# A change to a kernel

A Trainium2 kernel in raw Bass. Each change is traced through the code before it is run; then its result is given, and at the end why.

## The inputs

From the reference program:

~~~python
kernel_name = 'mk_seq_preln_d2_jaxref_r8_95cc84'
~~~

The reference program's inputs, by name, type and shape:

~~~text
L0_attn_X_embed: float32 [8, 512, 128]
L0_attn_Wq: float32 [128, 128]
L0_attn_bq: float32 [128]
L0_attn_Wk: float32 [128, 128]
L0_attn_bk: float32 [128]
L0_attn_Wv: float32 [128, 128]
L0_attn_bv: float32 [128]
L0_ffn_wqkv: float32 [2, 128, 1536]
L0_ffn_q_scale: float32 [2, 64]
L0_ffn_k_scale: float32 [2, 64]
L0_ffn_wo: float32 [2, 512, 128]
L0_ffn_ln_g: float32 [2, 128]
L0_ffn_ln_b: float32 [2, 128]
L0_ffn_w1: float32 [2, 128, 682]
L0_ffn_b1: float32 [2, 682]
L0_ffn_w2: float32 [2, 341, 128]
L0_ffn_b2: float32 [2, 128]
L1_attn_Wq: float32 [128, 128]
L1_attn_Wk: float32 [128, 128]
L1_attn_Wv: float32 [128, 128]
L1_attn_Wo: float32 [128, 128]
L1_ffn_gate_w: float32 [128, 8]
L1_ffn_w_gate: float32 [8, 128, 256]
L1_ffn_w_up: float32 [8, 128, 256]
L1_ffn_w_down: float32 [8, 256, 128]
L1_ffn_ws_gate: float32 [128, 256]
L1_ffn_ws_up: float32 [128, 256]
L1_ffn_ws_down: float32 [256, 128]
~~~

## The kernel

This version passes the check below. Parts that the changes do not touch are left out, as marked.

~~~python
from contextlib import ExitStack
import numpy as np
import concourse.bass as bass
from concourse import mybir
from concourse.alu_op_type import AluOpType as ALU
ACT = mybir.ActivationFunctionType
AX = mybir.AxisListType
F32 = mybir.dt.float32
BF16 = mybir.dt.bfloat16
U32 = mybir.dt.uint32
P = 128
SEQS, T = 8, 512
NT = T // P
LAYERS = 2
HEADS, DH = 8, 64
WINDOW = 64
NW = T // WINDOW
INNER = HEADS * DH
NP = INNER // P
HID = 341
HC, HT = 3, 114
CH, CD = 16, 8
RH = 8
EXPERTS, MH = 8, 256
ALL = EXPERTS + 1
SLOTS = 3
NEG = -(2.0 ** 100)
EPS = 1e-5
ROWS_QK, ROWS_ALL = 96, 128
def layer_steps(l):
    names = ["qk0", "v01", "qk1", "v23", "qk2", "qk3"] + [f"{n}{m}" for n in ("tn", "sm") for m in range(NT)] + \
        ["pt0", "pt1", "pv0", "pt2", "pv1", "pt3", "pv2", "pv3", "wo", "mean", "var", "hn", "w10", "w11", "w12", "w2"]
    return [f"{n}.{l}" for n in names]
FRONT = ["ln", "xn", "tp", "qkv", "scores", "x1", "xn2", "tp2"] + layer_steps(0) + layer_steps(1) + ["out"]
MAX_STEPS, EXP_STEPS = 6, 3
BACK = ["ln", "xn", "tp", "qkv", "parts"] + [
    f"{n}.{r}" for r in range(2) for n in
    ["pack"] + [f"max{i}" for i in range(MAX_STEPS)] + ["maxT", "mrow"] + [f"s0{i}" for i in range(EXP_STEPS)] +
    ["pv0"] + [f"s1{i}" for i in range(EXP_STEPS)] + ["pv1"]
] + ["turn", "otp", "wo", "xn2", "tp2", "route"] + [
    name for e in range(ALL) for name in [f"moe{e}"] + [f"dn{e - 1}"] * (e > 0)
] + [f"dn{ALL - 1}", "out"]
ORDER = ("BBBBFFFBFFFBFFFFFBFBBBBBBBFFFBFBBFBBBBFFFBBFFBFBFFBFBFFBFBFBBFFFBFBFFFBFBFFBFFBFBFFBFBFFBFBFBFBFBFBF"
         "FBBBFBFFBBBBFFBBFBFBFBBBFBFBFBFFF")
MAX_FILLS = [(0, [0, 1, 2, 3]), (0, [4, 5, 6, 7])] + [(1, [h, h + 1]) for h in range(0, RH, 2)] + \
    [(t, [h]) for t in (2, 3) for h in range(RH)]
EXP_FILLS = [f for a in (0, 2) for f in ([(a, 0)], [(a + 1, 0)], [(a, 1), (a, 3)], [(a + 1, 1), (a + 1, 3)],
                                         [(a, 2), (a + 1, 2)])]
def exp_places():
    out = {}
    for n, fill in enumerate(EXP_FILLS):
        at = 0
        for hd, kk in fill:
            out[(hd, kk)] = (n, at)
            at += T - kk * P
    return out
EXP_AT = exp_places()
class Half:
    def __init__(self, program):
        self.program = program
        self.step = next(program, None)
    def run(self, step):
        if self.step == step:
            self.step = next(self.program, None)
def run_alone(half, steps):
    for step in steps:
        half.run(step)
    assert half.step is None, half.step
def run_halves(engine, front, back):
    run_alone(Half(front(0)), FRONT)
    with engine.Fori(0, SEQS - 1) as t:
        halves = {"F": Half(front(t + 1)), "B": Half(back(t))}
        steps = {"F": iter(FRONT), "B": iter(BACK)}
        for half in ORDER:
            halves[half].run(next(steps[half]))
        for half in "FB":
            assert next(steps[half], None) is None and halves[half].step is None, halves[half].step
    run_alone(Half(back(SEQS - 1, last=True)), BACK)
class Signal:
    def __init__(self, nc, ctx, name, per, unit=1):
        self.sem, self.name, self.per, self.unit = ctx.enter_context(nc.semaphore(name)), name, per, unit
    def at(self, s, k):
        assert 1 <= k <= self.per, (self.name, k)
        return (s * self.per + k) * self.unit
class Chain(Signal):
    def start(self):
        self.k = 0
    def one(self):
        self.k += 1
        return 1
    def now(self, s):
        return self.at(s, self.k)
def finish(chain):
    assert chain.k == chain.per, f"{chain.name} {chain.k} != {chain.per}"
def program(nc, io, out):
    ctx = ExitStack()
    with ctx:
        def sb(name, shape, dt=F32):
            return ctx.enter_context(nc.sbuf_tensor(name, shape, dt))
        def sig(name, per, unit=1):
            return Signal(nc, ctx, name, per, unit)
        def chain(name, per):
            return Chain(nc, ctx, name, per)
# ... lines 104 to 118 left out
        cw = sb("cw", [P, 4, P])
# ... lines 120 to 127 left out
        consts = sb("consts", [P, 2])
# ... lines 129 to 141 left out
        kt = sb("kt", [P, NP, WINDOW + T])
        v = sb("v", [P, NT, INNER])
        v2 = sb("v2", [P, NT, INNER])
        small = sb("small", [P, 176])
        x2 = sb("x2", [P, NT, P])
        axt = qt[:, 0, :]
        aqt, akt = qt[:, 1, :], qt[:, 2, :]
# ... lines 149 to 153 left out
        qk = work1[:, :].rearrange("p (a b) -> p a b", a=NT)
        part = [work2[:, 1024 * i:1024 * (i + 1)] for i in range(2)]
        sq = [work2[:, 2048 + 1024 * i:3072 + 1024 * i] for i in range(2)]
        ss = small[:, 16:80].rearrange("p (a b) -> p a b", a=NT)
        rn = small[:, 80:144].rearrange("p (a b) -> p a b", a=NT)
        pr = work1[:, :].rearrange("p (m a c b) -> p m a c b", m=NT, a=2, b=P)
        pt = work2[:, :].rearrange("p (m a c b) -> p m a c b", m=NT, a=2, b=P)
        pmax = small[:, 144:176].rearrange("p (m b) -> p m b", m=NT)
        pbias = sb("pbias", [P, NT, HEADS])
        psum_ = sb("psums", [P, NT, HEADS])
        prec = sb("prec", [P, NT, HEADS])
        hg = work1[0:HT, 0:HC * T].rearrange("p (a b) -> p a b", a=HC)
        gel = [work1[0:HT, HC * T + i * T:HC * T + (i + 1) * T] for i in range(2)]
        dc, dsq, drs = (work1[:, (5 + i) * T:(6 + i) * T] for i in range(3))
# ... lines 168 to 174 left out
        brs = sb("brs", [P, 2, NT])
        bxt = sb("bxt", [P, T])
        x3 = sb("x3", [P, NT, P])
        pq = sb("pq", [P, RH, T], BF16)
        pk = sb("pk", [P, RH, T], BF16)
        va = sb("va", [P, NT, CH, 32])
        ctmp = sb("ctmp", [P, 4, T])
        big = sb("big", [P, 10, T])
        cmax = sb("cmax", [P, 2, RH, NT])
        mrow = sb("mrow", [RH * NT, 3, P], BF16)
        mrem = sb("mrem", [RH * NT, 2, P])
        outb = x3
        qkf, qkr = ctmp[:, 0:2, :], ctmp[:, 2:4, :]
        oc = ctmp
        parts = big[:, 0:3, :].bitcast(BF16).rearrange("p a (b c) -> p a b c", b=2)
        on = bxn
        ont = bxt
        crec = sb("crec", [P, CH])
# ... lines 193 to 198 left out
        fpair = [ctx.enter_context(nc.psum_tensor(f"ps{2 * i}", [P, 2, T], F32))[:, :, :] for i in range(2)]
        fb = [fpair[i // 2][:, i % 2, :] for i in range(4)]
        bb = [ctx.enter_context(nc.psum_tensor(f"ps{i}", [P, T], F32))[:, :] for i in range(4, 8)]
        scr = nc.dram_tensor("scr_parts", [3, 2, CH, CD, T], BF16).ap()
        scrm = nc.dram_tensor("scr_max", [3, RH * NT, P], BF16).ap()
        loaded = ctx.enter_context(nc.semaphore("constants_loaded"))
        ready_v = ctx.enter_context(nc.semaphore("vector_constants_ready"))
        ready_p = ctx.enter_context(nc.semaphore("gpsimd_constants_ready"))
        x3_free = ctx.enter_context(nc.semaphore("x3_free"))
# ... lines 208 to 212 left out
        l_v = sig("l_v_evacuated", LAYERS * 4)
        l_sq, l_rq, l_ss = sig("l_squares", LAYERS * 8), sig("l_q_products", LAYERS * 4), sig("l_square_sums", LAYERS * 4)
        l_rot, l_add = sig("l_rotary_products", LAYERS * 4), sig("l_rotary_sum", LAYERS * 4)
        l_ssc, l_rn, l_kn = sig("l_norms_guarded", LAYERS * 4), sig("l_inverse_norms", LAYERS * 4), sig("l_k_normalised", LAYERS * 4)
        l_v2 = sig("l_v_shifted", LAYERS * 2, 16)
        l_tq, l_tk = sig("l_q_turned", LAYERS * 4), sig("l_k_turned", LAYERS * 4)
        l_qt, l_kt = sig("l_qt", LAYERS * 4), sig("l_kt", LAYERS * 4)
# ... lines 220 to 222 left out
        l_pv, l_ot = sig("l_pv", LAYERS * 8), sig("l_ot", LAYERS * 4)
        l_wo, l_h1 = sig("l_wo", LAYERS), sig("l_h1", LAYERS)
        l_mean, l_dc, l_dsq, l_var = sig("l_mean", LAYERS), sig("l_centred", LAYERS), sig("l_centred_sq", LAYERS), sig("l_var", LAYERS)
        l_ve = sig("l_var_guarded", LAYERS)
        l_drs, l_dn, l_hn = sig("l_rstd", LAYERS), sig("l_dn", LAYERS), sig("l_hn", LAYERS)
        l_g, l_a, l_gelu, l_hg = sig("l_g", LAYERS * 3), sig("l_a", LAYERS * 3), sig("l_gelu", LAYERS * 3), sig("l_hg", LAYERS * 3)
        l_w2, l_h2 = sig("l_w2", LAYERS), sig("l_h2", LAYERS)
        f_ft, f_x2 = sig("f_out_turned", 1), sig("f_x2", 1)
        fv, fp = chain("front_vector", 6 + 4 * LAYERS), chain("front_gpsimd", 2)
        b_stats, b_rstd, b_xn, b_tp, b_xt = (sig(n, 2) for n in ("b_stats", "b_rstd", "b_xn", "b_turned", "b_xt"))
        c_qkv, c_qkf, c_v = sig("c_qkv", 3), sig("c_qkf", 2), sig("c_v", 1)
        c_parts, c_saved = sig("c_parts", 1), sig("c_parts_saved", 1, 16)
        c_packed = sig("c_packed", 2 * 18, 16)
        c_s1, c_m = sig("c_max_scores", 2 * 22), sig("c_row_max", 2 * 22)
        c_mt, c_mr = sig("c_max_turned", 2), sig("c_max_parts", 2)
        c_msaved, c_mpacked = sig("c_max_saved", 2, 16), sig("c_max_packed", 2, 16)
        c_s2, c_e = sig("c_scores", 4 * 10), sig("c_exp", 4 * 10)
        c_pv, c_oc = sig("c_pv", 4), sig("c_oc", 4)
        c_ot, c_on = sig("c_out_turned", 4), sig("c_out_norm", 4)
# ... lines 242 to 246 left out
        bv, bp = chain("back_vector", 30), chain("back_gpsimd", 2)
# ... lines 248 to 257 left out
        def _(pe):
# ... lines 259 to 261 left out
            def mm(o, a, b, start=True, stop=True):
                return nc.tensor.matmul(o, a, b, start=start, stop=stop, skip_group_check=True)
            def turn_tiles(bank, src):
                for tt in range(NT):
                    i = nc.tensor.transpose(bank[:, tt * P:(tt + 1) * P], src(tt), ident[:, :])
                return i
# ... lines 268 to 287 left out
                    def project_qk(m):
                        for j in (1, 0):
                            mm(fb[2 * (m % 2) + j], hs[:, m * P:(m + 1) * P],
                               wqkv[:, l, j * INNER:(j + 1) * INNER]).then_inc(l_qk.sem, 1)
                    def project_v(m, bank):
                        mm(fb[bank], hs[:, m * P:(m + 1) * P], wqkv[:, l, 2 * INNER:3 * INNER]).then_inc(l_vp.sem, 1)
# ... lines 294 to 346 left out
                    def turn_probs(m):
                        pe.wait_ge(l_pn.sem, l_pn.at(s, 4 * l + m + 1))
                        for a in range(2):
                            turn_tiles(fb[2 * min(m, 1) + a], lambda c: pr[:, m, a, c, :]).then_inc(l_pt.sem, 1)
# ... lines 351 to 415 left out
            def back(s, last=False):
# ... lines 417 to 421 left out
                mm(bb[1], cw[:, 0, :], bxt[:, :]).then_inc(c_qkv.sem, 1)
                mm(bb[2], cw[:, 1, :], bxt[:, :]).then_inc(c_qkv.sem, 1)
                for tt in range(NT):
                    i = mm(bb[3][:, tt * P:(tt + 1) * P], bxt[:, tt * P:(tt + 1) * P], cw[:, 2, :])
                i.then_inc(c_qkv.sem, 1)
                for r in range(2):
                    for n, (t, heads) in enumerate(MAX_FILLS):
                        if n % 4 == 0:
                            yield f"max{n // 4}.{r}"
                        if n == 0:
                            pe.wait_ge(c_packed.sem, c_packed.at(s, 18 * (r + 1)))
                            if r == 0:
                                pe.wait_ge(c_qkf.sem, c_qkf.at(s, 2))
                                pe.wait_ge(c_v.sem, c_v.at(s, 1))
# ... lines 436 to 439 left out
                            pe.wait_ge(c_m.sem, c_m.at(s, 22 * r + n - 3))
                        for j, hd in enumerate(heads):
                            at, cols = j * (t + 1) * P, (t + 1) * P
                            mm(bb[n % 4][:, at:at + cols], pq[0:ROWS_QK, hd, t * P:(t + 1) * P], pk[0:ROWS_QK, hd, 0:cols],
                               stop=False)
                            i = mm(bb[n % 4][:, at + t * P:at + cols], identb[:, :], causal_qk, start=False)
                        i.then_inc(c_s1.sem, 1)
# ... lines 447 to 450 left out
                    def scores(g, n):
                        k = 10 * (2 * r + g) + n
                        if n == 0 and g == 0:
                            pe.wait_ge(c_mr.sem, c_mr.at(s, r + 1))
                            pe.wait_ge(c_mpacked.sem, c_mpacked.at(s, r + 1))
                        if k % 20 >= 3:
                            pe.wait_ge(c_e.sem, c_e.at(s, k - 2))
                        bank = bb[k % 20 % 3]
                        at = 0
                        for hd, kk in EXP_FILLS[n]:
                            hh = 4 * g + hd
                            cols = T - kk * P
                            mm(bank[:, at:at + cols], pk[:, hh, kk * P:(kk + 1) * P], pq[:, hh, kk * P:T], stop=False)
                            i = mm(bank[:, at:at + P], identb[:, :], causal_kq, start=False)
                            at += cols
                        i.then_inc(c_s2.sem, 1)
                    for g in range(2):
                        for n in range(len(EXP_FILLS)):
# ... lines 469 to 505 left out
                def down(e):
                    pe.wait_ge(m_hid.sem, m_hid.at(s, 2 * e + 2))
                    if e == 0:
                        pe.wait_ge(r_m.sem, r_m.at(s, 1))
                    else:
                        pe.wait_ge(m_sum.sem, m_sum.at(s, e))
                    for tt in range(NT):
                        for c in range(2):
                            i = mm(bb[3][:, tt * P:(tt + 1) * P], hid[e % 2][:, c, tt * P:(tt + 1) * P],
                                   mw[:, e % SLOTS, 2 * MH + c * P:2 * MH + (c + 1) * P], start=(c == 0), stop=(c == 1))
                    i.then_inc(m_d.sem, 1)
# ... lines 517 to 534 left out
        def _(act):
            def front(s):
# ... lines 537 to 553 left out
                for l in range(LAYERS):
                    def squares(m):
                        act.wait_ge(l_qk.sem, l_qk.at(s, 8 * l + 2 * m + 1))
                        if m >= 2:
                            act.wait_ge(l_ss.sem, l_ss.at(s, 4 * l + m - 1))
                        nc.scalar.activation(sq[m % 2][:, INNER:2 * INNER], fb[2 * (m % 2) + 1], ACT.Square).then_inc(l_sq.sem, 1)
                        act.wait_ge(l_rq.sem, l_rq.at(s, 4 * l + m + 1))
                        nc.scalar.activation(sq[m % 2][:, 0:INNER], fb[2 * (m % 2)], ACT.Square).then_inc(l_sq.sem, 1)
                    def keep_v(m, bank):
                        act.wait_ge(l_vp.sem, l_vp.at(s, 4 * l + m + 1))
                        nc.scalar.copy(v[:, m, :], fb[bank][:, :]).then_inc(l_v.sem, 1)
# ... lines 565 to 593 left out
                    def keep_turned(m):
                        act.wait_ge(l_pt.sem, l_pt.at(s, 8 * l + 2 * m + 2))
                        nc.scalar.copy(pt[:, m, 1, :, :].rearrange("p a b -> p (a b)"), fb[2 * min(m, 1) + 1][:, :]).then_inc(l_pta.sem, 1)
                    def keep_out(m):
                        act.wait_ge(l_pv.sem, l_pv.at(s, 8 * l + 2 * m + 2))
                        nc.scalar.copy(qt[:, :, m * P:(m + 1) * P],
                                       fb[m % 2][:, :].rearrange("p (a b) -> p a b", b=P)).then_inc(l_ot.sem, 1)
# ... lines 601 to 618 left out
                    nc.scalar.activation(dsq, dc, ACT.Square).then_inc(l_dsq.sem, 1)
                    yield f"var.{l}"
                    act.wait_ge(l_var.sem, l_var.at(s, l + 1))
                    nc.scalar.activation(drs, fb[2][:, :], ACT.Identity, bias=consts[:, 0:1]).then_inc(l_ve.sem, 1)
                    yield f"hn.{l}"
                    act.wait_ge(l_dn.sem, l_dn.at(s, l + 1))
                    nc.scalar.activation(hn, dc, ACT.Identity, bias=lnb[:, l:l + 1], scale=lng[:, l:l + 1]).then_inc(l_hn.sem, 1)
                    for c in range(HC):
                        yield f"w1{c}.{l}"
# ... lines 628 to 632 left out
            def back(s, last=False):
                yield "tp"
                act.wait_ge(b_tp.sem, b_tp.at(s, 1))
                nc.scalar.copy(bxt[:, :], bb[0][:, :]).then_inc(b_xt.sem, 1)
                yield "qkv"
                act.wait_ge(c_qkv.sem, c_qkv.at(s, 1))
                nc.scalar.activation(qkf[:, 0, :], bb[1][:, :], ACT.Copy, scale=float(CD) ** -0.5).then_inc(c_qkf.sem, 1)
                act.wait_ge(c_qkv.sem, c_qkv.at(s, 2))
                nc.scalar.copy(qkf[:, 1, :], bb[2][:, :]).then_inc(c_qkf.sem, 1)
                for r in range(2):
                    for g in range(2):
                        gg = 2 * r + g
                        for n in range(len(EXP_FILLS)):
                            if n % 4 == 0:
                                yield f"s{g}{n // 4}.{r}"
                            if n == 0 and gg:
                                act.wait_ge(c_pv.sem, c_pv.at(s, gg))
                            k = 10 * gg + n
                            act.wait_ge(c_s2.sem, c_s2.at(s, k + 1))
                            nc.scalar.activation(big[:, n, :], bb[k % 20 % 3][:, :], ACT.Exp).then_inc(c_e.sem, 1)
                        yield f"pv{g}.{r}"
                        act.wait_ge(c_pv.sem, c_pv.at(s, gg + 1))
                        nc.scalar.copy(oc[:, gg, :], bb[3][:, :]).then_inc(c_oc.sem, 1)
                yield "otp"
                act.wait_ge(c_ont.sem, c_ont.at(s, 1))
                nc.scalar.copy(ont[:, :], bb[0][:, :]).then_inc(c_onx.sem, 1)
                yield "tp2"
                act.wait_ge(b_tp.sem, b_tp.at(s, 2))
                nc.scalar.copy(bxt[:, :], bb[2][:, :]).then_inc(b_xt.sem, 1)
                yield "route"
                act.wait_ge(r_m.sem, r_m.at(s, 1))
                nc.scalar.activation(rt[:, 1, :, :], rt[:, 0, :, :], ACT.Exp).then_inc(r_e.sem, 1)
                for e in range(ALL):
                    yield f"moe{e}"
                    for c in range(2):
                        n = 4 * e + 2 * c
                        act.wait_ge(m_g.sem, m_g.at(s, 2 * e + c + 1))
                        if e >= 2:
                            act.wait_ge(m_hid.sem, m_hid.at(s, 2 * e - 3 + c))
                        elif e == 0 and c == 0:
                            act.wait_ge(c_pv.sem, c_pv.at(s, 4))
                        nc.scalar.activation(silu[e % 2][:, c, :], bb[n % 3][:, :], ACT.Silu).then_inc(m_silu.sem, 1)
            run_halves(act, front, back)
        @block.vector
        def _(dve):
# ... lines 678 to 688 left out
            cp(maskb[:, :], maskf)
            cp(identb[:, :], ident[:, :])
            nc.vector.memset(consts[:, 0:1], EPS)
            nc.vector.memset(consts[:, 1:2], -0.5).then_inc(ready_v, 1)
            dve.wait_ge(ready_v, 1)
            dve.wait_ge(ready_p, 2)
            def moments(s, k, src, st, mv, stats, order):
                for tt in range(NT):
                    i = nc.vector.bn_stats(st[:, tt, :], src[:, tt, :])
                i.then_inc(order.sem, order.one())
                dve.wait_ge(order.sem, order.now(s))
                nc.vector.memset(pause[:, :], 0.0)
                for tt in range(NT):
                    i = nc.vector.bn_aggr(mv[:, tt, :], st[:, tt, :])
                i.then_inc(stats.sem, 1)
                dve.wait_ge(stats.sem, stats.at(s, k))
            def normalise(s, k, src, xn, mv, rs, rstd, out_sig):
                dve.wait_ge(rstd.sem, rstd.at(s, k))
                for tt in range(NT):
                    i = ts(xn[:, tt, :], src[:, tt, :], mv[:, tt, 0:1], rs[:, 1, tt:tt + 1], ALU.subtract, ALU.mult)
                i.then_inc(out_sig.sem, 1)
            def front(s):
# ... lines 711 to 741 left out
                for l in range(LAYERS):
                    def rotary(m):
                        for j in range(2):
                            if j == 0:
                                dve.wait_ge(l_qk.sem, l_qk.at(s, 8 * l + 2 * m + 2))
                            else:
                                dve.wait_ge(l_sq.sem, l_sq.at(s, 8 * l + 2 * m + 1))
                            if j == 0 and m >= 2:
                                dve.wait_ge(l_add.sem, l_add.at(s, 4 * l + m - 1))
                            q4 = fb[2 * (m % 2) + j].rearrange("p (a z c) -> p a z c", z=2, c=32)
                            p4 = part[m % 2][:, j * INNER:(j + 1) * INNER].rearrange("p (a z c) -> p a z c", z=2, c=32)
                            t4 = sinT[:, l, m, j, :].rearrange("p (z c) -> p z c", z=2)
                            tt_(p4, q4[:, :, ::-1, :], t4.unsqueeze(1).broadcast_to([P, HEADS, 2, 32]), ALU.mult)
                            tt_(qk[:, m, j * INNER:(j + 1) * INNER].rearrange("p (a c) -> p a c", c=DH),
                                fb[2 * (m % 2) + j].rearrange("p (a c) -> p a c", c=DH),
                                cosT[:, l, m, j, :].unsqueeze(1).broadcast_to([P, HEADS, DH]),
                                ALU.mult).then_inc((l_rot if j else l_rq).sem, 1)
                    def square_sums(m):
                        dve.wait_ge(l_sq.sem, l_sq.at(s, 8 * l + 2 * m + 2))
                        nc.vector.tensor_reduce(ss[:, m, :], sq[m % 2].rearrange("p (a b) -> p a b", b=DH), AX.X, ALU.add).then_inc(l_ss.sem, 1)
                        dve.wait_ge(l_ss.sem, l_ss.at(s, 4 * l + m + 1))
                        ts(ss[:, m, :], ss[:, m, :], 1e-24, None, ALU.max).then_inc(l_ssc.sem, 1)
                    for m in range(NT):
                        yield f"qk{m}.{l}"
                        rotary(m)
# ... lines 767 to 772 left out
                    def reciprocals(m):
                        dve.wait_ge(l_exp.sem, l_exp.at(s, 4 * l + m + 1))
                        nc.vector.reciprocal(prec[:, m, :], psum_[:, m, :]).then_inc(l_rec.sem, 1)
# ... lines 776 to 786 left out
                    def keep_turned(m):
                        dve.wait_ge(l_pt.sem, l_pt.at(s, 8 * l + 2 * m + 1))
                        cp(pt[:, m, 0, :, :].rearrange("p a b -> p (a b)"), fb[2 * min(m, 1)][:, :]).then_inc(l_ptv.sem, 1)
# ... lines 790 to 825 left out
            def back(s, last=False):
# ... lines 827 to 831 left out
                normalise(s, 1, x2, bxn, bmv, brs, b_rstd, b_xn)
                yield "parts"
                dve.wait_ge(c_qkf.sem, c_qkf.at(s, 2))
                cp(parts[:, 0, :, :], qkf).then_inc(bv.sem, bv.one())
                dve.wait_ge(bv.sem, bv.now(s))
                tt_(qkr, qkf, parts[:, 0, :, :], ALU.subtract).then_inc(bv.sem, bv.one())
                dve.wait_ge(bv.sem, bv.now(s))
                cp(parts[:, 1, :, :], qkr).then_inc(bv.sem, bv.one())
                dve.wait_ge(bv.sem, bv.now(s))
                tt_(parts[:, 2, :, :], qkr, parts[:, 1, :, :], ALU.subtract).then_inc(c_parts.sem, 1)
                dve.wait_ge(c_qkv.sem, c_qkv.at(s, 3))
                cp(va[:, :, :, 0:CD], bb[3][:, :].rearrange("p (a b c) -> p a b c", a=NT, c=CD)).then_inc(c_v.sem, 1)
                for r in range(2):
                    for n, (t, heads) in enumerate(MAX_FILLS):
# ... lines 846 to 921 left out
                def add_expert(e):
                    dve.wait_ge(m_d.sem, m_d.at(s, e + 1))
                    if e:
                        dve.wait_ge(m_sum.sem, m_sum.at(s, e))
                    if e == EXPERTS:
                        tt_(outb[:, :, :], bb[3][:, :].rearrange("p (a b) -> p a b", a=NT), outb[:, :, :], ALU.add).then_inc(m_sum.sem, 1)
                        return
                    for tt in range(NT):
                        i = stt(out=outb[:, tt, :], in0=bb[3][:, tt * P:(tt + 1) * P], scalar=gate[:, tt, e:e + 1],
                                in1=outb[:, tt, :], op0=ALU.mult, op1=ALU.add)
                    i.then_inc(m_sum.sem, 1)
# ... lines 933 to 949 left out
        def _(pool):
# ... lines 951 to 953 left out
            nc.gpsimd.memset(va[:, :, :, CD + 1:32], 0.0)
            nc.gpsimd.memset(va[:, :, :, CD:CD + 1], 1.0)
            nc.gpsimd.memset(mean_w[:, :], 1.0 / P)
            nc.gpsimd.memset(pq[:, :, :], 0.0)
            nc.gpsimd.memset(pk[:, :, :], 0.0).then_inc(ready_p, 1)
            pool.wait_ge(ready_p, 1)
            nc.gpsimd.memset(pk[96:99, :, :], 1.0).then_inc(ready_p, 1)
            def with_constant(out, x, k, op):
                return nc.gpsimd.tensor_tensor(out, x, consts[:, k:k + 1].broadcast_to([x.shape[0], x.shape[1]]), op)
            def inverse_root(out, x):
                return with_constant(out, x, 1, ALU.pow)
            def rstd(s, k, stats, mv, rs, order, done):
                pool.wait_ge(stats.sem, stats.at(s, k))
                with_constant(rs[:, 0, :], mv[:, :, 1], 0, ALU.add).then_inc(order.sem, order.one())
                pool.wait_ge(order.sem, order.now(s))
                inverse_root(rs[:, 1, :], rs[:, 0, :]).then_inc(done.sem, 1)
            def front(s):
# ... lines 971 to 975 left out
                for l in range(LAYERS):
                    def rotary_sum(m):
                        pool.wait_ge(l_rot.sem, l_rot.at(s, 4 * l + m + 1))
                        nc.gpsimd.tensor_tensor(qk[:, m, :], qk[:, m, :], part[m % 2], ALU.add).then_inc(l_add.sem, 1)
                    def inverse_norms(m):
                        pool.wait_ge(l_ssc.sem, l_ssc.at(s, 4 * l + m + 1))
                        inverse_root(rn[:, m, :], ss[:, m, :]).then_inc(l_rn.sem, 1)
                    def normalise_k(m):
                        pool.wait_ge(l_add.sem, l_add.at(s, 4 * l + m + 1))
                        pool.wait_ge(l_rn.sem, l_rn.at(s, 4 * l + m + 1))
                        k3 = qk[:, m, INNER:2 * INNER].rearrange("p (a b) -> p a b", b=DH)
                        nc.gpsimd.tensor_tensor(k3, k3, rn[:, m, HEADS:2 * HEADS].unsqueeze(2).broadcast_to([P, HEADS, DH]),
                                                ALU.mult).then_inc(l_kn.sem, 1)
                    for m in range(NT):
                        yield f"qk{m}.{l}"
                        rotary_sum(m)
                        if m:
                            normalise_k(m - 1)
                        inverse_norms(m)
                    yield f"tn0.{l}"
                    normalise_k(3)
                    def normalise_probs(m):
                        pool.wait_ge(l_rec.sem, l_rec.at(s, 4 * l + m + 1))
                        p3 = pr[:, m, :, :, :].rearrange("p a c b -> p (a c) b")
                        nc.gpsimd.tensor_tensor(p3, p3, prec[:, m, :].unsqueeze(2).broadcast_to([P, HEADS, P]), ALU.mult).then_inc(l_pn.sem, 1)
                    for m in range(1, NT):
                        yield f"sm{m}.{l}"
                        normalise_probs(m - 1)
                    yield f"pt1.{l}"
                    normalise_probs(3)
                    yield f"var.{l}"
                    pool.wait_ge(l_ve.sem, l_ve.at(s, l + 1))
                    inverse_root(drs, drs).then_inc(l_drs.sem, 1)
                finish(fp)
            def back(s, last=False):
                bp.start()
                yield "ln"
                rstd(s, 1, b_stats, bmv, brs, bp, b_rstd)
                yield "wo"
                rstd(s, 2, b_stats, bmv, brs, bp, b_rstd)
                finish(bp)
            run_halves(pool, front, back)
        @block.sync
        def _(sp):
# ... lines 1020 to 1022 left out
            def front(s):
                yield "ln"
                if not isinstance(s, int) or s:
                    sp.wait_ge(a_x1.sem, a_x1.at(s - 1, 1))
                sp.dma_start(xin[:, :, :], io["x"][bass.ds(s, 1), :, :].rearrange("o (a p) e -> p (o a) e", p=P)).then_inc(s_x.sem, 16)
                for l in range(LAYERS):
                    yield f"v23.{l}"
                    sp.wait_ge(l_v.sem, l_v.at(s, 4 * l + 4))
                    sp.dma_start(v2[64:128, :, :], v[0:64, :, :]).then_inc(l_v2.sem, 16)
                    sp.dma_start(v2[0:64, 1:NT, :], v[64:128, 0:NT - 1, :]).then_inc(l_v2.sem, 16)
            def load_expert(e):
                sp.dma_start(mw[:, e % SLOTS, :], io["experts"][e, :, :]).then_inc(s_mw[e % SLOTS].sem, 16)
            for e in range(SLOTS):
                load_expert(e)
            def back(s, last=False):
                yield "parts"
                sp.wait_ge(c_parts.sem, c_parts.at(s, 1))
                sp.dma_start(scr.rearrange("k j h d t -> (h d) k j t"), parts).then_inc(c_saved.sem, 16)
                for r in range(2):
                    yield f"pack.{r}"
                    sp.wait_ge(c_saved.sem, c_saved.at(s, 1))
                    if r:
                        sp.wait_ge(c_s2.sem, c_s2.at(s, 20))
                    hs_ = slice(r * RH, (r + 1) * RH)
                    for b in range(9):
                        for j, dst, k in ((0, pq, b // 3), (1, pk, b % 3)):
                            sp.dma_start(dst[CD * b:CD * (b + 1), :, :],
                                                            scr[k, j, hs_, :, :].rearrange("h d t -> d h t")).then_inc(c_packed.sem, 16)
                    yield f"mrow.{r}"
                    sp.wait_ge(c_mr.sem, c_mr.at(s, r + 1))
                    sp.dma_start(scrm.rearrange("k a b -> a k b"), mrow[:, :, :]).then_inc(c_msaved.sem, 16)
                    sp.wait_ge(c_msaved.sem, c_msaved.at(s, r + 1))
                    sp.dma_start(pq[96:99, :, :], scrm.rearrange("k (a c) b -> k a (c b)", a=RH)).then_inc(c_mpacked.sem, 16)
                for e in range(1, ALL):
                    yield f"dn{e - 1}"
                    sp.wait_ge(m_d.sem, m_d.at(s, e))
                    if e + SLOTS - 1 < ALL or not last:
                        load_expert((e - 1 + SLOTS) % ALL)
                yield f"dn{ALL - 1}"
                if not last:
                    sp.wait_ge(m_d.sem, m_d.at(s, ALL))
                    load_expert(SLOTS - 1)
                sp.wait_ge(m_sum.sem, m_sum.at(s, ALL))
                sp.dma_start(out[bass.ds(s, 1), :, :].rearrange("o (a p) e -> p (o a) e", p=P), outb[:, :, :]).then_inc(x3_free, 16)
# ... lines 1067 to 1075 left out
    scale = np.concatenate([base.astype(np.float64)[None, :] ** power[:, None]] * 2, -1)
# ... lines 1077 to 1082 left out
def masks():
    i, j = np.arange(P)[:, None] % WINDOW, np.arange(P)[None, :]
    keep = np.where(j < WINDOW, i <= j, j - WINDOW <= i)
    first = keep & ((np.arange(P)[:, None] >= WINDOW) | (j >= WINDOW))
    q, k = np.arange(P)[:, None], np.arange(P)[None, :]
    kept = np.concatenate([first] * 4 + [keep] * 4 + [k <= q, q <= k], 1)
    return np.where(kept, 0.0, NEG).astype(np.float32)
def kernel(**inputs):
# ... lines 1091 to 1096 left out
    gate = np.concatenate([a["L1_ffn_w_gate"], a["L1_ffn_ws_gate"][None]])
    up = np.concatenate([a["L1_ffn_w_up"], a["L1_ffn_ws_up"][None]])
    down = np.concatenate([a["L1_ffn_w_down"], a["L1_ffn_ws_down"][None]])
    arrays = {
        "x": a["L0_attn_X_embed"],
        "aw": np.stack([a["L0_attn_W" + n].T for n in "qkv"], 1),
        "ab": np.stack([a["L0_attn_b" + n] for n in "qkv"], 1),
# ... lines 1104 to 1110 left out
        "ln_g": a["L0_ffn_ln_g"].T,
        "ln_b": a["L0_ffn_ln_b"].T,
        "qk_scale": np.stack([a["L0_ffn_q_scale"], a["L0_ffn_k_scale"]], 1),
        "cw": np.stack([a["L1_attn_W" + n].T for n in "qkvo"], 1),
        "gate_w": a["L1_ffn_gate_w"],
        "experts": np.concatenate([gate, up, down.reshape(ALL, 2, P, P).transpose(0, 2, 1, 3).reshape(ALL, P, MH)], 2),
        "ident": np.eye(P, dtype=np.float32),
# ... lines 1118 to 1123 left out
    io = {k: nc.dram_tensor(f"in_{k}", x.shape, mybir.dt.from_np(x.dtype), kind="ExternalInput").ap() for k, x in arrays.items()}
    out = nc.dram_tensor("out", (SEQS, T, P), F32, kind="ExternalOutput").ap()
# ... lines 1126 to 1129 left out
~~~

## The check

Each version is built for the chip and then run in the instruction-level simulator with its race detector on. The run must end, and the outputs must be finite and agree with the reference within bounds. A version can fail by a data race, a semaphore race, a deadlock, NaN or inf, wrong values, a read of memory that it has not written, or a refusal by the build. The simulator fills memory that was never written with NaN and refuses most reads of bytes that still belong to an earlier tile.

## Change 1, to the kernel above

~~~diff
--- before.py
+++ after.py
@@ -28,20 +28,20 @@
 EPS = 1e-5
 ROWS_QK, ROWS_ALL = 96, 128
 def layer_steps(l):
-    names = ["qk0", "v01", "qk1", "v23", "qk2", "qk3"] + [f"{n}{m}" for n in ("tn", "sm") for m in range(NT)] + \
+    names = ["qk0", "v01", "qk1", "v23", "qk2", "qk3"] + [f"{n}{m}" for n in ("tn", "iq", "sm") for m in range(NT)] + \
         ["pt0", "pt1", "pv0", "pt2", "pv1", "pt3", "pv2", "pv3", "wo", "mean", "var", "hn", "w10", "w11", "w12", "w2"]
     return [f"{n}.{l}" for n in names]
 FRONT = ["ln", "xn", "tp", "qkv", "scores", "x1", "xn2", "tp2"] + layer_steps(0) + layer_steps(1) + ["out"]
 MAX_STEPS, EXP_STEPS = 6, 3
 BACK = ["ln", "xn", "tp", "qkv", "parts"] + [
     f"{n}.{r}" for r in range(2) for n in
-    ["pack"] + [f"max{i}" for i in range(MAX_STEPS)] + ["maxT", "mrow"] + [f"s0{i}" for i in range(EXP_STEPS)] +
+    [f"max{i}" for i in range(MAX_STEPS)] + ["maxT", "mrow"] + [f"s0{i}" for i in range(EXP_STEPS)] +
     ["pv0"] + [f"s1{i}" for i in range(EXP_STEPS)] + ["pv1"]
 ] + ["turn", "otp", "wo", "xn2", "tp2", "route"] + [
     name for e in range(ALL) for name in [f"moe{e}"] + [f"dn{e - 1}"] * (e > 0)
 ] + [f"dn{ALL - 1}", "out"]
-ORDER = ("BBBBFFFBFFFBFFFFFBFBBBBBBBFFFBFBBFBBBBFFFBBFFBFBFFBFBFFBFBFBBFFFBFBFFFBFBFFBFFBFBFFBFBFFBFBFBFBFBFBF"
-         "FBBBFBFFBBBBFFBBFBFBFBBBFBFBFBFFF")
+ORDER = ("BFFBFBFBFBFFBFBFBFBFFBFBFBFBFFBFBFBFBFFBFBFBFBFFBFBFBFBFFBFBFBFBFFBFBFBFBFBFFBFBFBFBFFBFBFBFBFFBFBFB"
+         "FBFFBFBFBFBFFBFBFBFBFFBFBFBFBFFBFBFBFBF")
 MAX_FILLS = [(0, [0, 1, 2, 3]), (0, [4, 5, 6, 7])] + [(1, [h, h + 1]) for h in range(0, RH, 2)] + \
     [(t, [h]) for t in (2, 3) for h in range(RH)]
 EXP_FILLS = [f for a in (0, 2) for f in ([(a, 0)], [(a + 1, 0)], [(a, 1), (a, 3)], [(a + 1, 1), (a + 1, 3)],
@@ -142,7 +142,7 @@
         kt = sb("kt", [P, NP, WINDOW + T])
         v = sb("v", [P, NT, INNER])
         v2 = sb("v2", [P, NT, INNER])
-        small = sb("small", [P, 176])
+        small = sb("small", [P, 304])
         x2 = sb("x2", [P, NT, P])
         axt = qt[:, 0, :]
         aqt, akt = qt[:, 1, :], qt[:, 2, :]
@@ -154,11 +154,12 @@
         qk = work1[:, :].rearrange("p (a b) -> p a b", a=NT)
         part = [work2[:, 1024 * i:1024 * (i + 1)] for i in range(2)]
         sq = [work2[:, 2048 + 1024 * i:3072 + 1024 * i] for i in range(2)]
-        ss = small[:, 16:80].rearrange("p (a b) -> p a b", a=NT)
-        rn = small[:, 80:144].rearrange("p (a b) -> p a b", a=NT)
+        ss = small[:, 16:144].rearrange("p (a b c) -> p a b c", a=NT, c=2)
+        rn = small[:, 144:208].rearrange("p (a b) -> p a b", a=NT)
+        ssg = small[:, 240:304].rearrange("p (a b) -> p a b", a=NT)
         pr = work1[:, :].rearrange("p (m a c b) -> p m a c b", m=NT, a=2, b=P)
         pt = work2[:, :].rearrange("p (m a c b) -> p m a c b", m=NT, a=2, b=P)
-        pmax = small[:, 144:176].rearrange("p (m b) -> p m b", m=NT)
+        pmax = small[:, 208:240].rearrange("p (m b) -> p m b", m=NT)
         pbias = sb("pbias", [P, NT, HEADS])
         psum_ = sb("psums", [P, NT, HEADS])
         prec = sb("prec", [P, NT, HEADS])
@@ -175,8 +176,8 @@
         brs = sb("brs", [P, 2, NT])
         bxt = sb("bxt", [P, T])
         x3 = sb("x3", [P, NT, P])
-        pq = sb("pq", [P, RH, T], BF16)
-        pk = sb("pk", [P, RH, T], BF16)
+        pq = [sb(f"pq{r}", [P, RH, T], BF16) for r in range(2)]
+        pk = [sb(f"pk{r}", [P, RH, T], BF16) for r in range(2)]
         va = sb("va", [P, NT, CH, 32])
         ctmp = sb("ctmp", [P, 4, T])
         big = sb("big", [P, 10, T])
@@ -186,7 +187,7 @@
         outb = x3
         qkf, qkr = ctmp[:, 0:2, :], ctmp[:, 2:4, :]
         oc = ctmp
-        parts = big[:, 0:3, :].bitcast(BF16).rearrange("p a (b c) -> p a b c", b=2)
+        parts = big[:, 0:3, :].bitcast(BF16).rearrange("p a (b c) -> p (a b) c", b=2).rearrange("p (j k) c -> p j k c", j=2)
         on = bxn
         ont = bxt
         crec = sb("crec", [P, CH])
@@ -199,8 +200,7 @@
         fpair = [ctx.enter_context(nc.psum_tensor(f"ps{2 * i}", [P, 2, T], F32))[:, :, :] for i in range(2)]
         fb = [fpair[i // 2][:, i % 2, :] for i in range(4)]
         bb = [ctx.enter_context(nc.psum_tensor(f"ps{i}", [P, T], F32))[:, :] for i in range(4, 8)]
-        scr = nc.dram_tensor("scr_parts", [3, 2, CH, CD, T], BF16).ap()
-        scrm = nc.dram_tensor("scr_max", [3, RH * NT, P], BF16).ap()
+        scr = nc.dram_tensor("scr_parts", [2, 3, CD, CH, T], BF16).ap()
         loaded = ctx.enter_context(nc.semaphore("constants_loaded"))
         ready_v = ctx.enter_context(nc.semaphore("vector_constants_ready"))
         ready_p = ctx.enter_context(nc.semaphore("gpsimd_constants_ready"))
@@ -213,7 +213,8 @@
         l_v = sig("l_v_evacuated", LAYERS * 4)
         l_sq, l_rq, l_ss = sig("l_squares", LAYERS * 8), sig("l_q_products", LAYERS * 4), sig("l_square_sums", LAYERS * 4)
         l_rot, l_add = sig("l_rotary_products", LAYERS * 4), sig("l_rotary_sum", LAYERS * 4)
-        l_ssc, l_rn, l_kn = sig("l_norms_guarded", LAYERS * 4), sig("l_inverse_norms", LAYERS * 4), sig("l_k_normalised", LAYERS * 4)
+        l_ssc, l_rk = sig("l_norms_guarded", LAYERS * 4), sig("l_inverse_k_norms", LAYERS * 4)
+        l_rn, l_kn = sig("l_inverse_q_norms", LAYERS * 4), sig("l_k_normalised", LAYERS * 4)
         l_v2 = sig("l_v_shifted", LAYERS * 2, 16)
         l_tq, l_tk = sig("l_q_turned", LAYERS * 4), sig("l_k_turned", LAYERS * 4)
         l_qt, l_kt = sig("l_qt", LAYERS * 4), sig("l_kt", LAYERS * 4)
@@ -223,7 +224,7 @@
         l_pv, l_ot = sig("l_pv", LAYERS * 8), sig("l_ot", LAYERS * 4)
         l_wo, l_h1 = sig("l_wo", LAYERS), sig("l_h1", LAYERS)
         l_mean, l_dc, l_dsq, l_var = sig("l_mean", LAYERS), sig("l_centred", LAYERS), sig("l_centred_sq", LAYERS), sig("l_var", LAYERS)
-        l_ve = sig("l_var_guarded", LAYERS)
+        l_ve = sig("l_var_log", LAYERS)
         l_drs, l_dn, l_hn = sig("l_rstd", LAYERS), sig("l_dn", LAYERS), sig("l_hn", LAYERS)
         l_g, l_a, l_gelu, l_hg = sig("l_g", LAYERS * 3), sig("l_a", LAYERS * 3), sig("l_gelu", LAYERS * 3), sig("l_hg", LAYERS * 3)
         l_w2, l_h2 = sig("l_w2", LAYERS), sig("l_h2", LAYERS)
@@ -232,10 +233,10 @@
         b_stats, b_rstd, b_xn, b_tp, b_xt = (sig(n, 2) for n in ("b_stats", "b_rstd", "b_xn", "b_turned", "b_xt"))
         c_qkv, c_qkf, c_v = sig("c_qkv", 3), sig("c_qkf", 2), sig("c_v", 1)
         c_parts, c_saved = sig("c_parts", 1), sig("c_parts_saved", 1, 16)
-        c_packed = sig("c_packed", 2 * 18, 16)
+        c_packed = sig("c_packed", 2 * 12, 16)
         c_s1, c_m = sig("c_max_scores", 2 * 22), sig("c_row_max", 2 * 22)
         c_mt, c_mr = sig("c_max_turned", 2), sig("c_max_parts", 2)
-        c_msaved, c_mpacked = sig("c_max_saved", 2, 16), sig("c_max_packed", 2, 16)
+        c_mpacked = sig("c_max_packed", 2 * 3, 16)
         c_s2, c_e = sig("c_scores", 4 * 10), sig("c_exp", 4 * 10)
         c_pv, c_oc = sig("c_pv", 4), sig("c_oc", 4)
         c_ot, c_on = sig("c_out_turned", 4), sig("c_out_norm", 4)
@@ -429,7 +430,7 @@
                         if n % 4 == 0:
                             yield f"max{n // 4}.{r}"
                         if n == 0:
-                            pe.wait_ge(c_packed.sem, c_packed.at(s, 18 * (r + 1)))
+                            pe.wait_ge(c_packed.sem, c_packed.at(s, 12 * (r + 1)))
                             if r == 0:
                                 pe.wait_ge(c_qkf.sem, c_qkf.at(s, 2))
                                 pe.wait_ge(c_v.sem, c_v.at(s, 1))
@@ -440,7 +441,7 @@
                             pe.wait_ge(c_m.sem, c_m.at(s, 22 * r + n - 3))
                         for j, hd in enumerate(heads):
                             at, cols = j * (t + 1) * P, (t + 1) * P
-                            mm(bb[n % 4][:, at:at + cols], pq[0:ROWS_QK, hd, t * P:(t + 1) * P], pk[0:ROWS_QK, hd, 0:cols],
+                            mm(bb[n % 4][:, at:at + cols], pq[r][0:ROWS_QK, hd, t * P:(t + 1) * P], pk[r][0:ROWS_QK, hd, 0:cols],
                                stop=False)
                             i = mm(bb[n % 4][:, at + t * P:at + cols], identb[:, :], causal_qk, start=False)
                         i.then_inc(c_s1.sem, 1)
@@ -452,7 +453,7 @@
                         k = 10 * (2 * r + g) + n
                         if n == 0 and g == 0:
                             pe.wait_ge(c_mr.sem, c_mr.at(s, r + 1))
-                            pe.wait_ge(c_mpacked.sem, c_mpacked.at(s, r + 1))
+                            pe.wait_ge(c_mpacked.sem, c_mpacked.at(s, 3 * (r + 1)))
                         if k % 20 >= 3:
                             pe.wait_ge(c_e.sem, c_e.at(s, k - 2))
                         bank = bb[k % 20 % 3]
@@ -460,7 +461,7 @@
                         for hd, kk in EXP_FILLS[n]:
                             hh = 4 * g + hd
                             cols = T - kk * P
-                            mm(bank[:, at:at + cols], pk[:, hh, kk * P:(kk + 1) * P], pq[:, hh, kk * P:T], stop=False)
+                            mm(bank[:, at:at + cols], pk[r][:, hh, kk * P:(kk + 1) * P], pq[r][:, hh, kk * P:T], stop=False)
                             i = mm(bank[:, at:at + P], identb[:, :], causal_kq, start=False)
                             at += cols
                         i.then_inc(c_s2.sem, 1)
@@ -619,7 +620,9 @@
                     nc.scalar.activation(dsq, dc, ACT.Square).then_inc(l_dsq.sem, 1)
                     yield f"var.{l}"
                     act.wait_ge(l_var.sem, l_var.at(s, l + 1))
-                    nc.scalar.activation(drs, fb[2][:, :], ACT.Identity, bias=consts[:, 0:1]).then_inc(l_ve.sem, 1)
+                    nc.scalar.activation(drs, fb[2][:, :], ACT.Ln, bias=consts[:, 0:1]).then_inc(l_ve.sem, 1)
+                    act.wait_ge(l_ve.sem, l_ve.at(s, l + 1))
+                    nc.scalar.activation(drs, drs, ACT.Exp, scale=-0.5).then_inc(l_drs.sem, 1)
                     yield f"hn.{l}"
                     act.wait_ge(l_dn.sem, l_dn.at(s, l + 1))
                     nc.scalar.activation(hn, dc, ACT.Identity, bias=lnb[:, l:l + 1], scale=lng[:, l:l + 1]).then_inc(l_hn.sem, 1)
@@ -689,6 +692,7 @@
             cp(maskb[:, :], maskf)
             cp(identb[:, :], ident[:, :])
             nc.vector.memset(consts[:, 0:1], EPS)
+            nc.vector.memset(ss[:, :, :, :], 1e-24)
             nc.vector.memset(consts[:, 1:2], -0.5).then_inc(ready_v, 1)
             dve.wait_ge(ready_v, 1)
             dve.wait_ge(ready_p, 2)
@@ -758,9 +762,9 @@
                                 ALU.mult).then_inc((l_rot if j else l_rq).sem, 1)
                     def square_sums(m):
                         dve.wait_ge(l_sq.sem, l_sq.at(s, 8 * l + 2 * m + 2))
-                        nc.vector.tensor_reduce(ss[:, m, :], sq[m % 2].rearrange("p (a b) -> p a b", b=DH), AX.X, ALU.add).then_inc(l_ss.sem, 1)
+                        nc.vector.tensor_reduce(ss[:, m, :, 0], sq[m % 2].rearrange("p (a b) -> p a b", b=DH), AX.X, ALU.add).then_inc(l_ss.sem, 1)
                         dve.wait_ge(l_ss.sem, l_ss.at(s, 4 * l + m + 1))
-                        ts(ss[:, m, :], ss[:, m, :], 1e-24, None, ALU.max).then_inc(l_ssc.sem, 1)
+                        nc.vector.tensor_reduce(ssg[:, m, :], ss[:, m, :, :], AX.X, ALU.max).then_inc(l_ssc.sem, 1)
                     for m in range(NT):
                         yield f"qk{m}.{l}"
                         rotary(m)
@@ -832,13 +836,13 @@
                 normalise(s, 1, x2, bxn, bmv, brs, b_rstd, b_xn)
                 yield "parts"
                 dve.wait_ge(c_qkf.sem, c_qkf.at(s, 2))
-                cp(parts[:, 0, :, :], qkf).then_inc(bv.sem, bv.one())
-                dve.wait_ge(bv.sem, bv.now(s))
-                tt_(qkr, qkf, parts[:, 0, :, :], ALU.subtract).then_inc(bv.sem, bv.one())
-                dve.wait_ge(bv.sem, bv.now(s))
-                cp(parts[:, 1, :, :], qkr).then_inc(bv.sem, bv.one())
-                dve.wait_ge(bv.sem, bv.now(s))
-                tt_(parts[:, 2, :, :], qkr, parts[:, 1, :, :], ALU.subtract).then_inc(c_parts.sem, 1)
+                cp(parts[:, :, 0, :], qkf).then_inc(bv.sem, bv.one())
+                dve.wait_ge(bv.sem, bv.now(s))
+                tt_(qkr, qkf, parts[:, :, 0, :], ALU.subtract).then_inc(bv.sem, bv.one())
+                dve.wait_ge(bv.sem, bv.now(s))
+                cp(parts[:, :, 1, :], qkr).then_inc(bv.sem, bv.one())
+                dve.wait_ge(bv.sem, bv.now(s))
+                tt_(parts[:, :, 2, :], qkr, parts[:, :, 1, :], ALU.subtract).then_inc(c_parts.sem, 1)
                 dve.wait_ge(c_qkv.sem, c_qkv.at(s, 3))
                 cp(va[:, :, :, 0:CD], bb[3][:, :].rearrange("p (a b c) -> p a b c", a=NT, c=CD)).then_inc(c_v.sem, 1)
                 for r in range(2):
@@ -954,10 +958,14 @@
             nc.gpsimd.memset(va[:, :, :, CD + 1:32], 0.0)
             nc.gpsimd.memset(va[:, :, :, CD:CD + 1], 1.0)
             nc.gpsimd.memset(mean_w[:, :], 1.0 / P)
-            nc.gpsimd.memset(pq[:, :, :], 0.0)
-            nc.gpsimd.memset(pk[:, :, :], 0.0).then_inc(ready_p, 1)
+            for r in range(2):
+                nc.gpsimd.memset(pq[r][:, :, :], 0.0)
+                i = nc.gpsimd.memset(pk[r][:, :, :], 0.0)
+            i.then_inc(ready_p, 1)
             pool.wait_ge(ready_p, 1)
-            nc.gpsimd.memset(pk[96:99, :, :], 1.0).then_inc(ready_p, 1)
+            for r in range(2):
+                i = nc.gpsimd.memset(pk[r][96:99, :, :], 1.0)
+            i.then_inc(ready_p, 1)
             def with_constant(out, x, k, op):
                 return nc.gpsimd.tensor_tensor(out, x, consts[:, k:k + 1].broadcast_to([x.shape[0], x.shape[1]]), op)
             def inverse_root(out, x):
@@ -977,12 +985,13 @@
                     def rotary_sum(m):
                         pool.wait_ge(l_rot.sem, l_rot.at(s, 4 * l + m + 1))
                         nc.gpsimd.tensor_tensor(qk[:, m, :], qk[:, m, :], part[m % 2], ALU.add).then_inc(l_add.sem, 1)
-                    def inverse_norms(m):
+                    def inverse_norms(m, j, done):
                         pool.wait_ge(l_ssc.sem, l_ssc.at(s, 4 * l + m + 1))
-                        inverse_root(rn[:, m, :], ss[:, m, :]).then_inc(l_rn.sem, 1)
+                        heads = slice(j * HEADS, (j + 1) * HEADS)
+                        inverse_root(rn[:, m, heads], ssg[:, m, heads]).then_inc(done.sem, 1)
                     def normalise_k(m):
                         pool.wait_ge(l_add.sem, l_add.at(s, 4 * l + m + 1))
-                        pool.wait_ge(l_rn.sem, l_rn.at(s, 4 * l + m + 1))
+                        pool.wait_ge(l_rk.sem, l_rk.at(s, 4 * l + m + 1))
                         k3 = qk[:, m, INNER:2 * INNER].rearrange("p (a b) -> p a b", b=DH)
                         nc.gpsimd.tensor_tensor(k3, k3, rn[:, m, HEADS:2 * HEADS].unsqueeze(2).broadcast_to([P, HEADS, DH]),
                                                 ALU.mult).then_inc(l_kn.sem, 1)
@@ -991,9 +1000,12 @@
                         rotary_sum(m)
                         if m:
                             normalise_k(m - 1)
-                        inverse_norms(m)
+                        inverse_norms(m, 1, l_rk)
                     yield f"tn0.{l}"
                     normalise_k(3)
+                    for m in range(NT):
+                        yield f"iq{m}.{l}"
+                        inverse_norms(m, 0, l_rn)
                     def normalise_probs(m):
                         pool.wait_ge(l_rec.sem, l_rec.at(s, 4 * l + m + 1))
                         p3 = pr[:, m, :, :, :].rearrange("p a c b -> p (a c) b")
@@ -1003,9 +1015,6 @@
                         normalise_probs(m - 1)
                     yield f"pt1.{l}"
                     normalise_probs(3)
-                    yield f"var.{l}"
-                    pool.wait_ge(l_ve.sem, l_ve.at(s, l + 1))
-                    inverse_root(drs, drs).then_inc(l_drs.sem, 1)
                 finish(fp)
             def back(s, last=False):
                 bp.start()
@@ -1037,22 +1046,21 @@
             def back(s, last=False):
                 yield "parts"
                 sp.wait_ge(c_parts.sem, c_parts.at(s, 1))
-                sp.dma_start(scr.rearrange("k j h d t -> (h d) k j t"), parts).then_inc(c_saved.sem, 16)
+                sp.dma_start(scr.rearrange("j k d h t -> (d h) j k t"), parts).then_inc(c_saved.sem, 16)
+                sp.wait_ge(c_saved.sem, c_saved.at(s, 1))
                 for r in range(2):
-                    yield f"pack.{r}"
-                    sp.wait_ge(c_saved.sem, c_saved.at(s, 1))
-                    if r:
-                        sp.wait_ge(c_s2.sem, c_s2.at(s, 20))
-                    hs_ = slice(r * RH, (r + 1) * RH)
+                    heads = slice(r * RH, (r + 1) * RH)
+                    for b in range(3):
+                        sp.dma_start(pk[r][3 * CD * b:3 * CD * (b + 1), :, :],
+                                     scr[1, :, :, heads, :].rearrange("k d h t -> (k d) h t")).then_inc(c_packed.sem, 16)
                     for b in range(9):
-                        for j, dst, k in ((0, pq, b // 3), (1, pk, b % 3)):
-                            sp.dma_start(dst[CD * b:CD * (b + 1), :, :],
-                                                            scr[k, j, hs_, :, :].rearrange("h d t -> d h t")).then_inc(c_packed.sem, 16)
+                        sp.dma_start(pq[r][CD * b:CD * (b + 1), :, :], scr[0, b // 3, :, heads, :]).then_inc(c_packed.sem, 16)
+                for r in range(2):
                     yield f"mrow.{r}"
                     sp.wait_ge(c_mr.sem, c_mr.at(s, r + 1))
-                    sp.dma_start(scrm.rearrange("k a b -> a k b"), mrow[:, :, :]).then_inc(c_msaved.sem, 16)
-                    sp.wait_ge(c_msaved.sem, c_msaved.at(s, r + 1))
-                    sp.dma_start(pq[96:99, :, :], scrm.rearrange("k (a c) b -> k a (c b)", a=RH)).then_inc(c_mpacked.sem, 16)
+                    for k in range(3):
+                        sp.dma_start(pq[r][96 + k:97 + k, :, :].rearrange("o a (c b) -> o (a c) b", b=P),
+                                     mrow[:, k, :].unsqueeze(0)).then_inc(c_mpacked.sem, 16)
                 for e in range(1, ALL):
                     yield f"dn{e - 1}"
                     sp.wait_ge(m_d.sem, m_d.at(s, e))
@@ -1097,6 +1105,7 @@
     gate = np.concatenate([a["L1_ffn_w_gate"], a["L1_ffn_ws_gate"][None]])
     up = np.concatenate([a["L1_ffn_w_up"], a["L1_ffn_ws_up"][None]])
     down = np.concatenate([a["L1_ffn_w_down"], a["L1_ffn_ws_down"][None]])
+    by_dim = lambda w: w.reshape(P, CH, CD).transpose(0, 2, 1).reshape(P, P)
     arrays = {
         "x": a["L0_attn_X_embed"],
         "aw": np.stack([a["L0_attn_W" + n].T for n in "qkv"], 1),
@@ -1111,7 +1120,7 @@
         "ln_g": a["L0_ffn_ln_g"].T,
         "ln_b": a["L0_ffn_ln_b"].T,
         "qk_scale": np.stack([a["L0_ffn_q_scale"], a["L0_ffn_k_scale"]], 1),
-        "cw": np.stack([a["L1_attn_W" + n].T for n in "qkvo"], 1),
+        "cw": np.stack([by_dim(a["L1_attn_W" + n].T) for n in "qk"] + [a["L1_attn_W" + n].T for n in "vo"], 1),
         "gate_w": a["L1_ffn_gate_w"],
         "experts": np.concatenate([gate, up, down.reshape(ALL, 2, P, P).transpose(0, 2, 1, 3).reshape(ALL, P, MH)], 2),
         "ident": np.eye(P, dtype=np.float32),
~~~

### Trace

1. The hunks in order.
   - `layer_steps` gains iq0..iq3, BACK loses `pack`, and ORDER is new.
   - `small` grows from 176 to 304 columns. `ss` takes 16:144 as pairs, `rn` 144:208, `pmax` 208:240, and the new `ssg` 240:304.
   - `pq` and `pk` become lists of two.
   - `parts` goes to order j, k. `scr` becomes [2,3,CD,CH,T], and `scrm` is removed.
   - `l_rk` is new and `l_rn` now covers q only.
   - `c_packed` has 24 per sequence, `c_mpacked` has 6, and `c_msaved` is gone.
   - PE waits and operands follow.
   - ACT computes `drs` by Ln then Exp.
   - DVE presets `ss` and guards by a max reduction.
   - Pool splits the inverse norms and drops its `var` step.
   - SP issues all packing in `parts`, and copies the maxima SBUF to SBUF.
   - The host permutes the q and k columns of `cw`.

2. Step counts. Each layer has 6+12+16 = 34 names, so FRONT = 8+68+1 = 77. BACK = 5 + 2·16 + 6 + 17 + 2 = 62. ORDER must hold 139 letters. Its first line splits as B, seven groups FFBFBFBFB, one FFBFBFBFBFB, two of nine, then FFBFBFB: 1+63+11+18+7 = 100. The second has FB, four groups of nine and F: 39. The B count is 1+28+5+8+4+16 = 62, leaving 77 F. The asserts hold.

3. Do the yields follow that order? Pool yields tn0, iq0..iq3, sm1..sm3, pt1. SP back yields parts, mrow.0, mrow.1, dn0... Both are subsequences. The waits on `l_rn` are left out. Pool's iq steps need only `l_ssc` and the earlier K work, so no cycle appears in the printed lines.

4. `ss`. 16:144 is 128 = 4·16·2 columns. The sums write `ss[:, m, :, 0]`, 16 values, and lane 1 holds 1e-24 from `nc.vector.memset(ss[:, :, :, :], 1e-24)`. That memset precedes the one incrementing `ready_v`, on which DVE waits. `tensor_reduce(ssg[:, m, :], ss[:, m, :, :], AX.X, ALU.max)` takes [P,16,2] to [P,16] after the `l_ss` wait. The values equal the old guard, and no view in `small` overlaps another.

5. Pool norms. K: `inverse_norms(m, 1, l_rk)` writes rn[:, m, 8:16], and `normalise_k` waits `l_rk.at(s, 4 * l + m + 1)`. Q: four increments of `l_rn` per layer, total 8, matching LAYERS*4. `ssg` is rewritten only by the squares of the next layer or of the next sequence, which lie behind this layer's attention. The removed Pool wait on `l_ve` served only the in-place power.

6. `drs`. ACT writes Ln(var+eps), increments `l_ve`, waits on it, then Exp with scale -0.5 gives (var+eps)^-0.5. It increments `l_drs` once per layer, as Pool did. The input from PSUM and SBUF bias are legal on ScalarE, and var+eps is positive. This closes.

7. Layout of the parts. `big[:, 0:3, :]` in bf16 is 3·1024 = 6·512, viewed as j=2, k=3, 512. `parts[:, :, 0, :]` is [P,2,512], the shape of `qkf`. `by_dim` puts column h*8+d at d*16+h. The save uses `(d h)`, with d stride 16·512 and h stride 512, so they merge. The DRAM view agrees with the permuted projection.

8. Packing. For pk, `scr[1, :, :, heads, :]` is [3,8,8,512]. k stride 65536 = 8·8192, so `(k d)` merges to 24 rows. Block b fills rows 24b+8k+d, which is the old b%3 order. For pq, rows 8b take k = b//3. Rows 72:96 are zeroed for both lists, and rows 96:99 of pk are set to ones. Values agree. There are 3+9 = 12 DMAs per r, 24 in all, equal to `2 * 12`.

9. Can PE's first wait on `c_packed` identify the r=0 transfers? At s=0, r=0 it is `c_packed.at(s, 12 * (r + 1))` = 192. The removed code issued the second group only after `sp.wait_ge(c_s2.sem, c_s2.at(s, 20))`, which PE reaches after its first `c_packed` wait. The new loop `for r in range(2):` has no wait between the groups after the single `c_saved` wait. SP therefore has 24 DMAs, worth 384, in flight on one semaphore while PE waits for 192.

10. Does one SP queue make 192 mean the first twelve? The Trainium skill's DMA page states that completion is not FIFO per issuing engine, and that two DMAs in flight sharing a semaphore let a wait pass before the earlier one landed. Here each pq transfer has 8 partitions and each pk one has 24, spread over up to sixteen engines finishing independently. Engine increments from the r=1 group, for example pk[1] rows 0:24, can fill the count while a pq[0] transfer is missing an engine's share. The first max matmul reads `pq[r][0:ROWS_QK, ...]` with r=0, so bytes may be stale. At r=1 the target is 384, the full total, which is sound. In the Fori trip s=3 the base is 1152, and the wait at 1344 lies midway through 1152..1536: the same ambiguity. The wait at 192 can be met by different increments, which is a semaphore race.

11. Reuse of pq[1] by the next sequence. SP waits `c_parts` of s+1, behind `c_qkf`, behind PE's next projections, which PE issues after its scores. PE's own full wait at r=1 also covers the reads of `scr`. This orders the rewrites.

12. Row maxima. mrow partition a*NT+c goes to row 96+k, columns a, c, b, the same order as through `scrm`. Each group is 3 DMAs. The r=1 group follows `c_mr` at 2, which PE's work after the first `c_mpacked` wait feeds, so unlike `c_packed` it is not ambiguous. The source `mrow[:, k, :].unsqueeze(0)` puts partitions in dim 1 behind a dim of size 1. The skill's DMA page warns of a later dim that steps whole partitions. Whether the size-one dim is folded is not visible, so it stays a secondary risk.

13. Space. Two more buffers of 8·512·2 = 8 KiB each add 16 KiB per partition, plus 512 bytes. Several allocations are left out, so no total can be formed.

14. Weighing. The arithmetic and layouts hold. The fault met first is the midway wait on `c_packed`, present in every sequence including the first. The partition-stepping source comes later and is less certain. The forecast is a semaphore race, with some chance of passing if same-queue DMAs are taken as ordered by the simulator.

Verdict before the run: it fails with a semaphore race (chance of passing: 27 in 100).

### Result

The version was refused by the build.

~~~text
ValueError: I-5760: neuron-cc cannot compile the DMA traced at kernel.py:1062. Its source access pattern on mrow is [[1, 1], [384, 32], [1, 128]] ([step, count] in elements, after Bass reshaped it to match the other side), starting at element 0. Dim 0 has a step of 1, but dim 0 on SB visits partitions, which are 384 elements apart in this tensor. To stay inside one partition, make that partition dim 0 with a count of 1 and put the steps in later dims, for example tile[p : p + 1, :].rearrange("o (a b) -> o a b", b=...). To visit several partitions, step a multiple of 384 elements, or issue one DMA for each step of dim 0.
  line 1136, in kernel: result = run_bass_kernel_spmd(nc, [{f"in_{k}": x for k, x in arrays.items()}], core_ids=[0])
~~~

## Trying a fix

The message refuses the DMA at line 1062: its source on `mrow` is [[1, 1], [384, 32], [1, 128]]. `mrow` is [32, 3, 128], so 384 elements are one partition, and `unsqueeze(0)` puts the 32 partitions in dim 1. Trace step 12 named this risk. The target is one partition of `pq[r]`, and the source as written does not lead with its partitions. A repair needs a reshaping side in DRAM, so the trip through `scrm` comes back for these lines; one DMA per `mrow` partition would take 96 per round. The two stages need `c_msaved` between them, and `c_mpacked` counts one DMA per round. No other printed DMA steps partitions late. Trace step 9's midway wait on `c_packed` is a second fault behind this one: each round gets its own semaphore of 12 DMAs.

~~~diff
--- before.py
+++ after.py
@@ -202,4 +202,5 @@
         bb = [ctx.enter_context(nc.psum_tensor(f"ps{i}", [P, T], F32))[:, :] for i in range(4, 8)]
         scr = nc.dram_tensor("scr_parts", [2, 3, CD, CH, T], BF16).ap()
+        scrm = nc.dram_tensor("scr_max", [3, RH * NT, P], BF16).ap()
         loaded = ctx.enter_context(nc.semaphore("constants_loaded"))
         ready_v = ctx.enter_context(nc.semaphore("vector_constants_ready"))
@@ -234,8 +235,8 @@
         c_qkv, c_qkf, c_v = sig("c_qkv", 3), sig("c_qkf", 2), sig("c_v", 1)
         c_parts, c_saved = sig("c_parts", 1), sig("c_parts_saved", 1, 16)
-        c_packed = sig("c_packed", 2 * 12, 16)
+        c_packed = [sig(f"c_packed{r}", 12, 16) for r in range(2)]
         c_s1, c_m = sig("c_max_scores", 2 * 22), sig("c_row_max", 2 * 22)
         c_mt, c_mr = sig("c_max_turned", 2), sig("c_max_parts", 2)
-        c_mpacked = sig("c_max_packed", 2 * 3, 16)
+        c_msaved, c_mpacked = sig("c_max_saved", 2, 16), sig("c_max_packed", 2, 16)
         c_s2, c_e = sig("c_scores", 4 * 10), sig("c_exp", 4 * 10)
         c_pv, c_oc = sig("c_pv", 4), sig("c_oc", 4)
@@ -431,5 +432,5 @@
                             yield f"max{n // 4}.{r}"
                         if n == 0:
-                            pe.wait_ge(c_packed.sem, c_packed.at(s, 12 * (r + 1)))
+                            pe.wait_ge(c_packed[r].sem, c_packed[r].at(s, 12))
                             if r == 0:
                                 pe.wait_ge(c_qkf.sem, c_qkf.at(s, 2))
@@ -454,5 +455,5 @@
                         if n == 0 and g == 0:
                             pe.wait_ge(c_mr.sem, c_mr.at(s, r + 1))
-                            pe.wait_ge(c_mpacked.sem, c_mpacked.at(s, 3 * (r + 1)))
+                            pe.wait_ge(c_mpacked.sem, c_mpacked.at(s, r + 1))
                         if k % 20 >= 3:
                             pe.wait_ge(c_e.sem, c_e.at(s, k - 2))
@@ -1053,13 +1054,13 @@
                     for b in range(3):
                         sp.dma_start(pk[r][3 * CD * b:3 * CD * (b + 1), :, :],
-                                     scr[1, :, :, heads, :].rearrange("k d h t -> (k d) h t")).then_inc(c_packed.sem, 16)
+                                     scr[1, :, :, heads, :].rearrange("k d h t -> (k d) h t")).then_inc(c_packed[r].sem, 16)
                     for b in range(9):
-                        sp.dma_start(pq[r][CD * b:CD * (b + 1), :, :], scr[0, b // 3, :, heads, :]).then_inc(c_packed.sem, 16)
+                        sp.dma_start(pq[r][CD * b:CD * (b + 1), :, :], scr[0, b // 3, :, heads, :]).then_inc(c_packed[r].sem, 16)
                 for r in range(2):
                     yield f"mrow.{r}"
                     sp.wait_ge(c_mr.sem, c_mr.at(s, r + 1))
-                    for k in range(3):
-                        sp.dma_start(pq[r][96 + k:97 + k, :, :].rearrange("o a (c b) -> o (a c) b", b=P),
-                                     mrow[:, k, :].unsqueeze(0)).then_inc(c_mpacked.sem, 16)
+                    sp.dma_start(scrm.rearrange("k a b -> a k b"), mrow[:, :, :]).then_inc(c_msaved.sem, 16)
+                    sp.wait_ge(c_msaved.sem, c_msaved.at(s, r + 1))
+                    sp.dma_start(pq[r][96:99, :, :], scrm.rearrange("k (a c) b -> k a (c b)", a=RH)).then_inc(c_mpacked.sem, 16)
                 for e in range(1, ALL):
                     yield f"dn{e - 1}"
~~~

Both DMAs of the maxima now have their partitions in dim 0, in the form that the passing kernel used, and `scrm` is reused only after PE has waited on the earlier `c_mpacked`. Each `c_packed[r]` reaches its full 12 DMAs at the wait, so no later transfer of the same sequence can fill it. One semaphore more than the counts need is the small cost. The new ORDER and the left-out waits have not been run yet and hold the remaining risk. Chance of passing: 70 in 100.

The patched version passed the check.

The pass confirms the two patched spots together: the maxima go through `scrm`, and each `c_packed[r]` counts 12 DMAs. It was not run on a chip. No run tested the `c_packed` hunks alone. The patch cures the fault for the check but gives up the direct SBUF copy. "A repair needs a reshaping side in DRAM" is too strong: the message also offers "one DMA for each step of dim 0". The 96 DMAs that the try names are one for each of the 32 partitions of `mrow` and each of its three parts. That `scrm` is reused only after PE's wait on the earlier `c_mpacked` rests partly on left-out lines, those that lead from PE's scores to `c_mr`.

## Why change 1 failed

The rule comes from the message: dim 0 of an SBUF side visits partitions, and its step must be a multiple of one partition row. The Trainium skill's DMA page agrees that the partition is taken from dim 0 only. Before the change, `mrow[:, :, :]` kept its partitions in dim 0, and the regrouping was done on the DRAM side.

The rule for the shared `c_packed` is separate. When a wait counts DMA increments, as here, an increment that it did not count is safe only when it is ordered after the wait or after the increments that the wait counted. The r=1 group was ordered after neither; the old `c_s2` wait on SP had supplied that order.

On a chip. The build refuses this version, so no program exists and nothing reaches a chip.

The trace in hindsight. Step 12 had the right line and the right warning, then left it as "a secondary risk" because folding of the size-one dim was not visible. It checked the element order and the semaphore count, but did not write out step and count of the source.

Step 14 ranked the runtime fault first, although a refusal by the build comes before any run.

The second fault, in steps 9 and 10, was never reached by a run. The reasoning of those steps holds by the rule for waits. Whether the checker would have reported the shared semaphore was not tested.

To carry over. When a change reshapes an SBUF side of a DMA, write out step and count of that side, as matched to the other side. Partition steps must stand in dim 0, and `unsqueeze(0)` on a multi-partition slice moves them to dim 1.
